# A change to a kernel

A Trainium2 kernel in raw Bass. Each change is traced through the code before it is run; then its result is given, and at the end why.

## The inputs

The reference program's inputs, by name, type and shape:

~~~text
x: float32 [64, 128, 512]
adj: float32 [64, 128, 128]
L0_gnn_n2e_q_w: float32 [512, 512]
L0_gnn_n2e_q_b: float32 [512]
L0_gnn_n2e_k_w: float32 [512, 512]
L0_gnn_n2e_k_b: float32 [512]
L0_gnn_n2e_v_w: float32 [512, 512]
L0_gnn_n2e_v_b: float32 [512]
L0_gnn_e2n_q_w: float32 [512, 512]
L0_gnn_e2n_q_b: float32 [512]
L0_gnn_e2n_k_w: float32 [512, 512]
L0_gnn_e2n_k_b: float32 [512]
L0_gnn_e2n_v_w: float32 [512, 512]
L0_gnn_e2n_v_b: float32 [512]
L0_gnn_norm1_g: float32 [512]
L0_gnn_norm1_b: float32 [512]
L0_gnn_norm2_g: float32 [512]
L0_gnn_norm2_b: float32 [512]
L0_gnn_norm3_g: float32 [512]
L0_gnn_norm3_b: float32 [512]
L0_gnn_ffn_w1: float32 [2048, 512]
L0_gnn_ffn_b1: float32 [2048]
L0_gnn_ffn_w2: float32 [512, 2048]
L0_gnn_ffn_b2: float32 [512]
~~~

## The kernel

This version passes the check below. Parts that the changes do not touch are left out, as marked.

~~~python
from contextlib import ExitStack
import concourse.bass as bass
from concourse import mybir
P = 128
D = 512
C = D // P
B = 64
T = B * P
GB = 4
GT = GB * P
NG = B // GB
H = 8
HD = D // H
FF = 4 * D
FC = FF // P
# ... lines 16 to 21 left out
F16 = mybir.dt.float16
# ... lines 23 to 36 left out
NORM_TILES = {"dve_scratch": [P, 2 + GB], "moments": [P, GB, 2], "spread": [P, GB], "rstd": [P, GB]}
def wait(engine, semaphore, value):
    if isinstance(value, int) and value <= 0:
        return
    engine.wait_ge(semaphore, value)
# ... lines 42 to 61 left out
class Shared:
    def __init__(self, nc, ctx):
        def sb(n, shape, dtype=F32):
            return ctx.enter_context(nc.sbuf_tensor(n, shape, dtype))
        def sem(n):
            return ctx.enter_context(nc.semaphore(n))
        self.weight_hi = {w: sb(f"weight_{w}_hi", [P, C, D], F32R) for w in "vkq"}
        self.weight_lo = {w: sb(f"weight_{w}_lo", [P, C, D], F32R) for w in "vkq"}
        self.source_raw = sb("source_raw", [P, C, GT])
        self.source_hi = [sb(f"source_hi{p}", [P, C, GT], F32R) for p in range(2)]
        self.source_lo = [sb(f"source_lo{p}", [P, C, GT], F32R) for p in range(2)]
        self.bias_row = sb("bias_row", [P, D])
# ... lines 74 to 84 stand in the diff
        self.feed_forward = {n: sb(f"ffn_{n}", shape) for n, shape in {"bias_1": [P, FC], "stats": [P, GB, 6], **NORM_TILES}.items()}
        self.proj_bank, self.score_bank = (
            [ctx.enter_context(nc.psum_tensor(f"{n}{i}", [P, 512], F32)) for i in range(count)]
# ... lines 88 to 94 stand in the diff
            def sb(n, shape, dtype=F32R):
                return reused.enter_context(nc.sbuf_tensor(n, shape, dtype))
            def block_of(n):
                return sb(f"{n}_hi", [P, C, D]), sb(f"{n}_lo", [P, C, D])
# ... lines 99 to 109 left out
        self.pieces = []
# ... lines 111 to 122 left out
    def load(self, sp, n):
        wait(sp, self.ready, n - 1)
        half = self.raw[:, 2 * (n % 2):2 * (n % 2) + 2, :]
        sp.dma_start(half, self.pieces[n][0]).then_inc(self.arrived[n % 2], 16)
    def high(self, act, n):
        act.wait_ge(self.arrived[n % 2], 16 * (n // 2 + 1))
        half = self.raw[:, 2 * (n % 2):2 * (n % 2) + 2, :]
        self.nc.scalar.copy(self.pieces[n][1], half).then_inc(self.hi_ready, 1)
    def low(self, dve, n):
        _, hi, lo = self.pieces[n]
# ... lines 133 to 139 stand in the diff
    def ends(group):
        return isinstance(group, int) and group == last_group
    def opens(group):
        return isinstance(group, int) and group % NG == 0 and group < last_group
    def below(group, count):
        return isinstance(group, int) and group < count
    def at(group, value):
        return isinstance(group, int) and group == value
# ... lines 148 to 151 left out
    def sb(n, shape, dtype, where):
        return where.enter_context(nc.sbuf_tensor(f"att_{n}", shape, dtype))
    def sem(n):
        return ctx.enter_context(nc.semaphore(f"att_{n}"))
    def bank(n):
        return ctx.enter_context(nc.psum_tensor(f"att_{n}", [P, 512], F32))
# ... lines 158 to 166 stand in the diff
    stats = small["stats"]
    dve_scratch, moments, spread, rstd = (small[n] for n in NORM_TILES)
    with ExitStack() as early:
        weight_raw = {w: sb(f"weight_{w}_raw", [P, C, D], F32, early) for w in "vkq"}
    with ExitStack() as reused:
# ... lines 172 to 180 left out
        adj = sb("adj", [P, GB, P], F32, reused)
        mask = sb("mask", [P, GB, P], F32, reused)
        probs = sb("probs", [P, UNIT, P], F32, reused)
        p_hi = sb("p_hi", [P, UNIT, P], F16, reused)
        p_lo = sb("p_lo", [P, UNIT, P], F16, reused)
        pt_hi = sb("pt_hi", [P, UNIT, P], F16, reused)
# ... lines 187 to 192 stand in the diff
    tokens_in = [sem(f"tokens_in{u}") for u in range(C)]
    source_in, bias_v_in = m.source_in, m.bias_row_in
    weight_hi, weight_lo = sem("weight_hi"), sem("weight_lo")
    first_source_in, first_weight_in = ([sem(f"first_{w}_in{c}") for c in range(C)] for w in ("source", "weight"))
    zeroed, sp_steps = sem("zeroed"), sem("sp_steps")
    source_hi_ready, source_ready = m.source_hi_ready, m.source_ready
    query_hi_ready, query_ready = sem("query_hi_ready"), sem("query_ready")
    key_half_ready = sem("key_half_ready")
    projected, proj_hi_ready, proj_split = sem("projected"), sem("proj_hi_ready"), sem("proj_split")
    v_middle_ready, values_ready = sem("v_middle_ready"), sem("values_ready")
    mask_ready = sem("mask_ready")
    scored, masked, exped = sem("scored"), sem("masked"), sem("exped")
    p_hi_ready, p_lo_ready, hi_turned, lo_turned = sem("p_hi_ready"), sem("p_lo_ready"), sem("hi_turned"), sem("lo_turned")
    weighed, inverted = sem("weighed"), sem("inverted")
# ... lines 207 to 213 stand in the diff
    query_view = passes[1]["query_source"].rearrange("(c p) t -> p c t", p=P)
    residual_view = residual.rearrange("(b p) d -> p b d", p=P)
    out_view = [p["out_features"].rearrange("(c p) t -> p c t", p=P) for p in passes]
    out_tokens_view = passes[1]["out_tokens"].rearrange("(b p) d -> p b d", p=P)
# ... lines 218 to 223 left out
    def pass_of(group, own):
        return group // NG if isinstance(group, int) else own
    def pair(data, u):
        return data[:, :, u * P:(u + 1) * P]
    def weight_in(sp, n, w):
        sp.dma_start(weight_raw[w][:], passes[n]["w" + w].rearrange("(c p) n -> p c n", p=P)).then_inc(weights_in[w], 16)
    def value_bias_in(sp, n):
        sp.dma_start(bias_v[:], row(passes[n]["bv"])).then_inc(bias_v_in, 16)
    def load_source(sp, g, own):
# ... lines 233 to 240 stand in the diff
        n = pass_of(g, own)
        sp.dma_start(pair(tokens, u), residual_view[:, bass.ds((g - n * NG) * GB, GB), u * P:(u + 1) * P]).then_inc(tokens_in[u], 16)
    def turn_probabilities(sp, n):
        wait(sp, weighed, n)
        sp.sem_inc(sp_steps, 1)
        sp.wait_ge(p_hi_ready, 2 * n + 2)
        sp.sem_inc(sp_steps, 1)
        sp.dma_start_transpose(pt_hi[:], p_hi[:].rearrange("p j i -> p (j i)")).then_inc(hi_turned, 16)
# ... lines 249 to 258 stand in the diff
        sp.dma_start(out_tokens_view[:, bass.ds((g - NG) * GB, GB), :], total[parity][:]).then_inc(tokens_out, 16)
    @block.sync
    def _(sp):
        value_weights = passes[0]["wv"].rearrange("(c p) n -> p c n", p=P)
        for c in range(C):
            sp.dma_start(source_raw[:, c, :], source_view[0][:, c, 0:GT]).then_inc(first_source_in[c], 16)
# ... lines 265 to 271 stand in the diff
            sp.dma_start(tile, data).then_inc(constants_in, 16)
        sp.dma_start(adj[:], passes[0]["adjacency"][:, 0:GB, :]).then_inc(adj_in, 16)
        load_source(sp, 1, 0)
        value_bias_in(sp, 0)
# ... lines 276 to 284 stand in the diff
                following = g + 1 - after * NG
                sp.wait_ge(mask_ready, g + 1)
                sp.dma_start(adj[:], passes[after]["adjacency"][:, bass.ds(following * GB, GB), :]).then_inc(adj_in, 16)
# ... lines 288 to 291 left out
            if own == 1 and after == 1:
                sp.wait_ge(query_ready, C * (g + 1 - NG))
                sp.dma_start(query_raw[:], query_view[:, :, bass.ds((g + 1 - NG) * GT, GT)]).then_inc(query_in, 16)
            if after == 2:
                sp.wait_ge(query_ready, C * NG)
                for n in range(2):
# ... lines 298 to 312 stand in the diff
                sp.wait_ge(biased, C * NG)
# ... lines 314 to 338 stand in the diff
            act.wait_ge(first_source_in[c], 16)
            nc.scalar.copy(source_hi[0][:, c, :], source_raw[:, c, :]).then_inc(source_hi_ready, 1)
            act.wait_ge(first_weight_in[c], 16)
            nc.scalar.copy(wh["v"][:, c, :], weight_raw["v"][:, c, :]).then_inc(weight_hi, 1)
        def weights_high(n, w):
            act.wait_ge(weights_in[w], 16 * n + (0 if w == "v" else 16))
            for c in range(C):
# ... lines 346 to 352 stand in the diff
            act.wait_ge(projected, n + 1)
            nc.scalar.copy(v_part[parity][0][:, b, :], value_bank(g, b)[:]).then_inc(proj_hi_ready, 1)
        def key_high(g, own, u):
            act.wait_ge(projected, key_place(g, u) + 1)
            nc.scalar.activation(k_hi[0:HD, 0, :], key_bank(u)[0:HD, :], ACT.Identity,
                                 bias=bias_k[own][0:HD, u:u + 1]).then_inc(key_half_ready, 1)
            nc.scalar.activation(k_hi[HD:P, 1, :], key_bank(u)[HD:P, :], ACT.Identity,
                                 bias=bias_k[own][HD:P, u:u + 1]).then_inc(proj_hi_ready, 1)
# ... lines 361 to 387 left out
        def body(g, parity, before, own, after):
            if ends(g):
                n = C * g - 1
                for h in range(2):
                    exponentials(n, 1, h)
# ... lines 393 to 398 stand in the diff
                first = starts(g) and u == 0
                if u == 2 and own != after:
                    act.wait_ge(projected, value_place(g, 3) + 1)
                    if after == 1:
# ... lines 403 to 414 left out
                key_high(g, own, u)
                query_high(g, own, u)
# ... lines 417 to 433 stand in the diff
                    value_high(g + 1, 1 - parity, u - 2)
            if own != after and after == 1:
# ... lines 436 to 438 left out
        over_passes(body)
    def inverse_spread(pool, g):
# ... lines 441 to 447 stand in the diff
        nc.gpsimd.memset(pool_scratch[:], 0.0).then_inc(zeroed, 1)
        pool.wait_ge(zeroed, 6)
        def value_low(g, parity, b):
# ... lines 451 to 453 left out
            nc.gpsimd.tensor_tensor(v_part[parity][2][:, b, :], v_rest[:, b % 2, :], v_part[parity][1][:, b, :],
                                    ALU.subtract).then_inc(values_ready, 1)
# ... lines 456 to 460 left out
        def split_source(g, parity, chunks):
            for c in chunks:
                pool.wait_ge(source_hi_ready, C * g + C + c + 1)
                nc.gpsimd.tensor_tensor(source_lo[1 - parity][:, c, :], source_raw[:, c, :],
                                        source_hi[1 - parity][:, c, :].bitcast(F32), ALU.subtract).then_inc(source_ready, 1)
        def add_bias(g, u):
            pool.wait_ge(tokens_in[u], 16 * g + 16)
            nc.gpsimd.tensor_tensor(pair(tokens, u), pair(tokens, u),
                                    bias_v[:, u * P:(u + 1) * P].rearrange("p (o d) -> p o d", o=1).to_broadcast([P, GB, P]),
                                    ALU.add).then_inc(biased, 1)
        value_low(0, 0, 0)
        pool.wait_ge(bias_v_in, 16)
# ... lines 473 to 481 stand in the diff
            add_bias(g, 2)
            if not starts(g):
                inverse_spread(pool, g - 1)
            value_low(g, parity, 3)
# ... lines 486 to 502 stand in the diff
        nc.vector.reciprocal(row_inverse[:, u % 2, :], row_sum[:, u % 2, :]).then_inc(inverted, 1)
        dve.wait_ge(inverted, n + 1)
# ... lines 505 to 512 stand in the diff
            b, column = j // 2, u * P + (j % 2) * HD
            here = slice(column, column + HD)
            last = nc.vector.scalar_tensor_tensor(total[parity][:, b, here], out_bank[:, j * HD:(j + 1) * HD],
                                                  row_inverse[:, u % 2, j:j + 1], tokens[:, b, here], ALU.mult, ALU.add)
        last.then_inc(summed, 1)
# ... lines 518 to 525 left out
    def _(dve):
# ... lines 527 to 530 left out
        def weights_low(n, w, chunks=range(C)):
            for c in chunks:
                dve.wait_ge(weight_hi, C * (3 * n + "vkq".index(w)) + c + 1)
                nc.vector.tensor_tensor(wl[w][:, c, :], weight_raw[w][:, c, :], wh[w][:, c, :].bitcast(F32),
                                        ALU.subtract).then_inc(weight_lo, 1)
        for c in range(C):
            dve.wait_ge(source_hi_ready, c + 1)
            nc.vector.tensor_tensor(source_lo[0][:, c, :], source_raw[:, c, :], source_hi[0][:, c, :].bitcast(F32),
                                    ALU.subtract).then_inc(source_ready, 1)
# ... lines 540 to 546 stand in the diff
            wait(dve, values_ready, GB * g + b - 1)
            nc.vector.tensor_tensor(v_rest[:, b % 2, :], value_bank(g, b)[:], v_part[parity][0][:, b, :],
                                    ALU.subtract).then_inc(proj_split, 1)
# ... lines 550 to 577 left out
        def first_queries():
            for c in range(C):
                dve.wait_ge(query_hi_ready, c + 1)
                nc.vector.tensor_tensor(query_lo[:, c, :], query_raw[:, c, :], query_hi[:, c, :].bitcast(F32),
                                        ALU.subtract).then_inc(query_ready, 1)
        def body(g, parity, before, own, after):
            if ends(g):
                n = C * g - 1
                mask_and_maximum(n, None)
                for h in range(2):
# ... lines 588 to 593 stand in the diff
                first = starts(g) and u == 0
                if first:
# ... lines 596 to 599 left out
                if u == 0:
                    dve.wait_ge(adj_in, 16 * g + 16)
                    wait(dve, masked, UNIT * C * g)
                    nc.vector.tensor_scalar(mask[:], adj[:], 0.0, MASKED, ALU.is_le, ALU.mult).then_inc(mask_ready, 1)
                    if not first:
                        value_rest(g, parity, 1)
                elif u < C - 1:
# ... lines 607 to 614 stand in the diff
                key_low(g, own, u)
                query_low(g, own, u)
                if u == 2 and own != after:
                    if after == 1:
                        weights_low(1, "v")
                    else:
                        feed_forward.low(dve, 0)
                        feed_forward.low(dve, 1)
                if u < 2:
                    if not starts(g):
# ... lines 625 to 641 stand in the diff
            pe.wait_ge(values_ready, GB * g + GB)
        wait(pe, summed, n)
        pe.wait_ge(hi_turned, 16 * (n + 1))
        pe.wait_ge(lo_turned, 16 * (n + 1))
        for j in range(UNIT):
# ... lines 647 to 651 left out
            for i, (p, value) in enumerate(products):
                last = nc.tensor.matmul(out, p, value, start=(i == 0), stop=(i == len(products) - 1))
        last.then_inc(weighed, 1)
    @block.tensor
    def _(pe):
        def parts(a, b):
            return ((a[0], b[0]), (a[0], b[1]), (a[1], b[0]))
        def project(place, bank, products, chunks=range(C)):
            if chunks[0] == 0:
                wait(pe, proj_split, place - PROJ_BANKS + 1)
            for c in chunks:
                for i, (stationary, moving) in enumerate(products(c)):
# ... lines 664 to 670 stand in the diff
            for c in range(C):
                if opens(g) and b == 0:
                    if starts(g):
                        pe.wait_ge(source_ready, c + 1)
# ... lines 675 to 682 stand in the diff
            x = [s[parity] for s in (source_hi, source_lo)]
            project(key_place(g, u) + skipped(g, u), key_bank(u), lambda c: parts([w[:, c, u * P:(u + 1) * P] for w in (wh["k"], wl["k"])],
                                                                  [s[:, c, :] for s in x]))
        def queries(g, parity, own, u):
            if u == 0:
                if own == 1:
                    pe.wait_ge(query_ready, C * (g - NG) + C)
# ... lines 690 to 693 left out
                                                                      [s[:, c, :] for s in x]))
# ... lines 695 to 701 stand in the diff
                b = 2 * h + i
                products = parts([q[:, b * P:(b + 1) * P] for q in (q_hi, q_lo)],
                                 [k[:, :, b * P:(b + 1) * P] for k in (k_hi, k_lo)])
                for n, (q, k) in enumerate(products):
                    last = nc.tensor.matmul(
# ... lines 707 to 711 left out
        def body(g, parity, before, own, after):
            if ends(g):
                return
            for u in range(C):
                keys(g, parity, own, u)
# ... lines 717 to 757 stand in the diff
def feed_forward_pass(nc, ctx, m, block, weights, attention, source, nodes, x, b2, node_gain, node_shift, gain, shift, out):
    def starts(group):
        return isinstance(group, int) and group == 0
    def ends(group):
        return isinstance(group, int) and group == NG
    def whole(group):
        return not (isinstance(group, int) and group >= NG - 1)
    def sem(n):
# ... lines 766 to 772 stand in the diff
    bias_1 = m.feed_forward["bias_1"]
    pool_scratch = m.pool_scratch
    dve_scratch, moments, spread, rstd = (m.feed_forward[n] for n in NORM_TILES)
    stats = m.feed_forward["stats"]
    up_bank = m.proj_bank[0:2]
    down_bank = m.score_bank + m.proj_bank[2:4]
    tokens_in = sem("tokens_in")
    source_in, source_hi_ready, source_ready = m.source_in, m.source_hi_ready, m.source_ready
    x_in, x_shifted = sem("x_in"), sem("x_shifted")
    before = 2 * NG
# ... lines 783 to 785 left out
    spread_ready, rstd_ready, centred = sem("spread_ready"), sem("rstd_ready"), sem("centred")
    gained, topped = sem("gained"), sem("topped")
    node_rows_in, bias_joined, scaled = sem("node_rows_in"), sem("bias_joined"), sem("scaled")
    stored, last_stored = sem("stored"), sem("last_stored")
    source_view = source.rearrange("(c p) t -> p c t", p=P)
    nodes_view = nodes.rearrange("(b p) d -> p b d", p=P)
    x_view = x.rearrange("(b p) d -> p b d", p=P)
    out_view = out.rearrange("(b p) d -> p b d", p=P)
    AHEAD = 4
# ... lines 795 to 824 stand in the diff
                load_source(g + 1)
            if not starts(g):
                wait(sp, topped, GB * (g - 1))
                sp.dma_start(x_tile[:], x_view[:, bass.ds((g - 1) * GB, GB), :]).then_inc(x_in, 16)
                if ends(g):
                    for b in range(GB):
                        sp.wait_ge(centred, GB * (g - 1) + b + 1)
# ... lines 832 to 843 left out
    def _(act):
# ... lines 845 to 848 left out
        def body(g, parity):
            for c in range(FC):
                act.wait_ge(raised, FC * g + c + 1)
                wait(act, hidden_ready, FC * g + c - 1)
                nc.scalar.activation(hidden[:, c % 2, :], up_bank[c % 2][:], ACT.Gelu,
                                     bias=bias_1[:, c:c + 1]).then_inc(activated, 1)
# ... lines 855 to 872 stand in the diff
        def finish():
            g = NG - 1
            pool.wait_ge(x_in, 16 * NG)
            for b in range(GB):
                nc.gpsimd.tensor_tensor(x_tile[:, b, :], x_tile[:, b, :], shift_row[:], ALU.add).then_inc(x_shifted, 1)
# ... lines 878 to 913 left out
    def _(dve):
# ... lines 915 to 961 left out
        def body(g, parity):
            for c in range(FC):
                if not ends(g):
                    dve.wait_ge(hidden_hi_ready, FC * g + c + 1)
                    nc.vector.tensor_tensor(hidden_lo[:, c % 2, :], hidden[:, c % 2, :], hidden_hi[:, c % 2, :].bitcast(F32),
                                            ALU.subtract).then_inc(hidden_ready, 1)
                if starts(g):
                    if AHEAD + c < len(weights.pieces):
# ... lines 970 to 977 stand in the diff
                        dve.wait_ge(lowered, GB * (g - 1) + b + 1)
                        dve.wait_ge(biased, GB * (g - 1) + b + 1)
                        nc.vector.tensor_tensor(tokens[:, b, :], down_bank[b][:], tokens[:, b, :], ALU.add).then_inc(summed, 1)
# ... lines 981 to 1006 left out
    def _(pe):
        for semaphore, value in attention["banks_free"]:
# ... lines 1009 to 1011 left out
        def up(g, parity, c):
# ... lines 1013 to 1020 left out
            for i, (w, s) in enumerate(products):
                last = nc.tensor.matmul(up_bank[c % 2][:], w, s, start=(i == 0), stop=(i == len(products) - 1))
            last.then_inc(raised, 1)
        def down(g, c):
# ... lines 1025 to 1029 left out
            for b in range(GB):
                products = parts([h[:, c % 2, b * P:(b + 1) * P] for h in (hidden_hi, hidden_lo)],
                                 [w[:, c % 4, :] for w in weights.w2[c // 4]])
                for i, (h, w) in enumerate(products):
                    last = nc.tensor.matmul(down_bank[b][:], h, w, start=(c == 0 and i == 0), stop=(c == FC - 1 and i == 2))
                if c == FC - 1:
                    last.then_inc(lowered, 1)
        def body(g, parity):
# ... lines 1038 to 1045 stand in the diff
                    attention["weigh_last"](pe, 2 + WEIGH.index(c))
                if c == 0 and not starts(g):
# ... lines 1048 to 1054 stand in the diff
        block = ctx.enter_context(nc.Block())
# ... lines 1056 to 1062 stand in the diff
    import numpy as np
    import concourse.bacc as bacc
# ... lines 1065 to 1071 left out
    x = np.ascontiguousarray(inputs["x"]).reshape(T, D)
    adj = np.asarray(inputs["adj"])
    arrays = {
        "x": x,
# ... lines 1076 to 1082 stand in the diff
            arrays[f"{side}_{p}_w"] = weights_t(f"{side}_{p}_w")
        for p in "qk":
            arrays[f"{side}_{p}_b"] = columns(f"{side}_{p}_b")
        arrays[f"{side}_v_b"] = vector(f"{side}_v_b")
# ... lines 1087 to 1096 left out
    scratch = {"edges_t": nc.dram_tensor("edges_t", (D, T), F32).ap(),
               "nodes_t": nc.dram_tensor("nodes_t", (D, T), F32).ap(),
               "nodes": nc.dram_tensor("nodes", (T, D), F32).ap()}
# ... lines 1100 to 1106 stand in the diff
    return result.results[0]["out"].reshape(B, P, D)
~~~

## The check

Each version is built for the chip and then run in the instruction-level simulator with its race detector on. The run must end, and the outputs must be finite and agree with the reference within bounds. A version can fail by a data race, a semaphore race, a deadlock, NaN or inf, wrong values, a read of memory that it has not written, or a refusal by the build. The simulator fills memory that was never written with NaN and refuses most reads of bytes that still belong to an earlier tile.

## Change 1, to the kernel above

~~~diff
--- before.py
+++ after.py
@@ -74,11 +74,11 @@
         self.gain_row = sb("gain_row", [P, D])
         self.shift_row = sb("shift_row", [P, D])
         self.normed = sb("normed", [P, GB, D])
-        self.turned = sb("turned", [P, 2, C, P])
+        self.turned = sb("turned", [P, C, 2, P])
         self.half = sb("minus_half", [P, GB])
         self.pool_scratch = sb("pool_scratch", [P, 4])
         self.attention = {n: sb(f"att_{n}", shape) for n, shape in {
-            "identity": [P, P], "bias_q0": [P, C], "bias_q1": [P, C], "bias_k0": [P, C], "bias_k1": [P, C],
+            "shift_by_mean": [P, GB], "bias_q0": [P, C], "bias_q1": [P, C], "bias_k0": [P, C], "bias_k1": [P, C],
             "gain0": [P, C], "gain1": [P, C], "shift0": [P, C], "shift1": [P, C],
             "minus_max": [P, UNIT], "row_sum": [P, 2, UNIT], "row_inverse": [P, 2, UNIT], "stats": [P, GB, C, 6],
             **NORM_TILES}.items()}
@@ -88,7 +88,7 @@
             for n, count in (("proj", PROJ_BANKS), ("score", 2)))
         self.source_in, self.source_hi_ready, self.source_ready = sem("source_in"), sem("source_hi_ready"), sem("source_ready")
         self.bias_row_in, self.norm_in = sem("bias_row_in"), sem("norm_in")
-        self.turned_out = [sem("turned_out0"), sem("turned_out1")]
+        self.turned_out = sem("turned_out")
 class FeedForwardWeights:
     def __init__(self, nc, ctx, m, w1, w2, b1):
         with ExitStack() as reused:
@@ -133,7 +133,7 @@
         dve.wait_ge(self.hi_ready, n + 1)
         half = self.raw[:, 2 * (n % 2):2 * (n % 2) + 2, :]
         self.nc.vector.tensor_tensor(lo, half, hi.bitcast(F32), ALU.subtract).then_inc(self.ready, 1)
-def attention_passes(nc, ctx, m, block, passes, feed_forward, nodes_features, residual, identity_in):
+def attention_passes(nc, ctx, m, block, passes, feed_forward, nodes_features, residual):
     last_group = 2 * NG
     def starts(group):
         return isinstance(group, int) and group == 0
@@ -158,9 +158,9 @@
     wh, wl, source_raw, source_hi, source_lo = m.weight_hi, m.weight_lo, m.source_raw, m.source_hi, m.source_lo
     bias_v, turned, half = m.bias_row, m.turned, m.half
     proj_bank, score_bank = m.proj_bank, m.score_bank
-    out_bank, turn_bank = bank("out"), bank("turn")
+    out_bank = bank("out")
     small = m.attention
-    identity, minus_max, row_sum, row_inverse = (small[n] for n in ("identity", "minus_max", "row_sum", "row_inverse"))
+    shift_by_mean, minus_max, row_sum, row_inverse = (small[n] for n in ("shift_by_mean", "minus_max", "row_sum", "row_inverse"))
     bias_q, bias_k, gain_column, shift_column = (
         [small[f"{w}{n}"] for n in range(2)] for w in ("bias_q", "bias_k", "gain", "shift"))
     pool_scratch = m.pool_scratch
@@ -187,6 +187,9 @@
         pt_lo = sb("pt_lo", [P, UNIT, P], F16, reused)
         tokens = sb("tokens", [P, GB, D], F32, reused)
         even_sum = sb("even_sum", [P, GB, D], F32, reused)
+        token_hi = sb("token_hi", [P, 2, D], F16, reused)
+        token_lo = sb("token_lo", [P, 2, D], F16, reused)
+    turned_hi, turned_lo = (data[:].bitcast(F16).rearrange("p (b c t) -> p b c t", b=2, c=C) for data in (m.gain_row, m.shift_row))
     total = [even_sum, m.normed]
     weights_in = {w: sem(f"weight_{w}_in") for w in "vkq"}
     constants_in, query_in, adj_in = sem("constants_in"), sem("query_in"), sem("adj_in")
@@ -207,7 +210,9 @@
     biased, summed, stats_ready, moments_ready = sem("biased"), sem("summed"), sem("stats_ready"), sem("moments_ready")
     spread_ready, rstd_ready = sem("spread_ready"), sem("rstd_ready")
     centred = sem("centred")
-    turned_ready, turned_copied = sem("turned_ready"), sem("turned_copied")
+    token_hi_ready, token_lo_ready = sem("token_hi_ready"), sem("token_lo_ready")
+    token_hi_turned, token_lo_turned = sem("token_hi_turned"), sem("token_lo_turned")
+    mean_scaled, turned_high, turned_whole = sem("mean_scaled"), sem("turned_high"), sem("turned_whole")
     turned_out = m.turned_out
     tokens_out = sem("tokens_out")
     source_view = [f.rearrange("(c p) t -> p c t", p=P) for f in (passes[0]["source"], passes[1]["source"], nodes_features)]
@@ -233,8 +238,7 @@
         sp.wait_ge(source_ready, C * g)
         n = pass_of(g, own)
         if n >= 1:
-            for s in turned_out:
-                sp.wait_ge(s, 32 * (g - NG + 1))
+            sp.wait_ge(turned_out, 32 * (g - NG + 1))
         sp.dma_start(source_raw[:], source_view[n][:, :, bass.ds((g - n * NG) * GT, GT)]).then_inc(source_in, 16)
     def load_tokens(sp, g, own, u):
         wait(sp, summed, C * (g - 1) + u + 1)
@@ -249,10 +253,23 @@
         sp.wait_ge(p_lo_ready, 2 * n + 2)
         sp.sem_inc(sp_steps, 1)
         sp.dma_start_transpose(pt_lo[:], p_lo[:].rearrange("p j i -> p (j i)")).then_inc(lo_turned, 16)
-    def store_turned(sp, g, own, b):
-        sp.wait_ge(turned_copied, GB * g + b + 1)
+    def turn_tokens(sp, g, q):
+        n = 2 * g + q
+        wait(sp, turned_whole, n)
+        sp.sem_inc(sp_steps, 1)
+        sp.wait_ge(token_hi_ready, n + 1)
+        sp.sem_inc(sp_steps, 1)
+        sp.dma_start_transpose(turned_hi.rearrange("p b c t -> p (b c) t"),
+                               token_hi[:].rearrange("p b d -> p (b d)")).then_inc(token_hi_turned, 16)
+        sp.wait_ge(token_lo_ready, n + 1)
+        sp.sem_inc(sp_steps, 1)
+        sp.dma_start_transpose(turned_lo.rearrange("p b c t -> p (b c) t"),
+                               token_lo[:].rearrange("p b d -> p (b d)")).then_inc(token_lo_turned, 16)
+    def store_turned(sp, g, own, q):
+        sp.wait_ge(turned_whole, 2 * g + q + 1)
         n = pass_of(g, own)
-        sp.dma_start(out_view[n][:, :, bass.ds((g - n * NG) * GT + b * P, P)], turned[:, b % 2]).then_inc(turned_out[b % 2], 16)
+        sp.dma_start(out_view[n][:, :, bass.ds((g - n * NG) * GT + q * 2 * P, 2 * P)],
+                     turned[:].rearrange("p c b t -> p c (b t)")).then_inc(turned_out, 16)
     def store_tokens(sp, g, parity):
         sp.wait_ge(centred, GB * g + GB)
         sp.sem_inc(sp_steps, 1)
@@ -265,7 +282,7 @@
             sp.dma_start(weight_raw["v"][:, c, :], value_weights[:, c, :]).then_inc(first_weight_in[c], 16)
         weight_in(sp, 0, "k")
         weight_in(sp, 0, "q")
-        for tile, data in ((identity[:], identity_in), (bias_q[0][:], passes[0]["bq"]), (bias_k[0][:], passes[0]["bk"]),
+        for tile, data in ((bias_q[0][:], passes[0]["bq"]), (bias_k[0][:], passes[0]["bk"]),
                            (bias_q[1][:], passes[1]["bq"]), (bias_k[1][:], passes[1]["bk"]),
                            (gain_column[0][:], passes[0]["gain"]), (shift_column[0][:], passes[0]["shift"]),
                            (gain_column[1][:], passes[1]["gain"]), (shift_column[1][:], passes[1]["shift"])):
@@ -276,9 +293,11 @@
         load_tokens(sp, 0, 0, 0)
         def body(g, parity, before, own, after):
             if ends(g):
-                store_turned(sp, g - 2, 1, GB - 1)
                 feed_forward.load_bias(sp)
                 turn_probabilities(sp, C * g - 1)
+                store_turned(sp, g - 2, 1, 0)
+                turn_tokens(sp, g - 2, 1)
+                store_turned(sp, g - 2, 1, 1)
                 return
             load_tokens(sp, g, own, 1)
             if not at(g, last_group - 1):
@@ -298,15 +317,14 @@
                     feed_forward.load(sp, n)
             if not starts(g):
                 turn_probabilities(sp, C * g - 1)
-            if not below(g, 2):
-                store_turned(sp, g - 2, own, 3)
             load_tokens(sp, g, own, 2)
             turn_probabilities(sp, C * g)
+            if not below(g, 2):
+                store_turned(sp, g - 2, (g - 2) // NG, 0)
+                turn_tokens(sp, g - 2, 1)
             load_tokens(sp, g, own, 3)
             load_source(sp, g + 2, own)
             turn_probabilities(sp, C * g + 1)
-            if not starts(g):
-                store_turned(sp, g - 1, before, 0)
             if own != after and after == 1:
                 sp.wait_ge(weight_lo, 4 * C)
                 sp.dma_start(query_raw[:], query_view[:, :, 0:GT]).then_inc(query_in, 16)
@@ -314,25 +332,30 @@
                 value_bias_in(sp, 1)
             if not at(g, last_group - 1):
                 load_tokens(sp, g + 1, after, 0)
+            turn_probabilities(sp, C * g + 2)
+            if not below(g, 2):
+                store_turned(sp, g - 2, (g - 2) // NG, 1)
             if not starts(g):
-                store_turned(sp, g - 1, before, 1)
-            turn_probabilities(sp, C * g + 2)
-            if not starts(g):
-                store_turned(sp, g - 1, before, 2)
+                turn_tokens(sp, g - 1, 0)
                 if before == 1:
                     store_tokens(sp, g - 1, 1 - parity)
             if after == 2:
                 for n in range(2, 4):
                     feed_forward.load(sp, n)
         over_passes(body)
-    def copy_turned(act, g, own, b):
-        own = pass_of(g, own)
-        act.wait_ge(turned_ready, GB * g + b + 1)
-        wait(act, turned_out[b % 2], 16 * (2 * g + b // 2))
+    def centre(act, g, parity, graphs):
+        act.wait_ge(mean_scaled, 2 * g + 2)
+        for b in graphs:
+            data = total[parity][:, b, :]
+            nc.scalar.activation(data, data, ACT.Identity, bias=shift_by_mean[:, b:b + 1], scale=rstd[:, b:b + 1]).then_inc(centred, 1)
+    def scale_turned(act, g, q):
+        n = 2 * g + q
+        own = g // NG
+        act.wait_ge(token_hi_turned, 16 * (n + 1))
+        wait(act, turned_out, 16 * n)
         for c in range(C):
-            last = nc.scalar.activation(turned[:, b % 2, c, :], turn_bank[:, c * P:(c + 1) * P], ACT.Identity,
-                                        bias=shift_column[own][:, c:c + 1], scale=gain_column[own][:, c:c + 1])
-        last.then_inc(turned_copied, 1)
+            nc.scalar.activation(turned[:, c, :, :], turned_hi[:, :, c, :], ACT.Identity, bias=shift_column[own][:, c:c + 1],
+                                 scale=gain_column[own][:, c:c + 1]).then_inc(turned_high, 1)
     @block.scalar
     def _(act):
         for c in range(C):
@@ -346,7 +369,7 @@
                 nc.scalar.copy(wh[w][:, c, :], weight_raw[w][:, c, :]).then_inc(weight_hi, 1)
         for w in "kq":
             weights_high(0, w)
-        act.wait_ge(constants_in, 9 * 16)
+        act.wait_ge(constants_in, 8 * 16)
         act.wait_ge(zeroed, 6)
         def value_high(g, parity, b):
             n = value_place(g, b)
@@ -393,6 +416,8 @@
                     probabilities_high(n, h)
                 feed_forward.high(act, 2)
                 feed_forward.high(act, 3)
+                scale_turned(act, g - 2, 0)
+                scale_turned(act, g - 2, 1)
                 return
             for u in range(C):
                 n = C * g + u - 1
@@ -417,17 +442,16 @@
                 if u < 2:
                     split_source(g, parity, range(2 * u, 2 * u + 2))
                 if u == 0 and not below(g, 2):
-                    copy_turned(act, g - 2, own, 3)
+                    scale_turned(act, g - 2, 0)
+                if u == 2 and not below(g, 2):
+                    scale_turned(act, g - 2, 1)
                 if u == 2 and not starts(g):
-                    copy_turned(act, g - 1, before, 0)
-                    copy_turned(act, g - 1, before, 1)
+                    centre(act, g - 1, 1 - parity, range(0, 2))
                 if u == 3:
+                    if not starts(g):
+                        centre(act, g - 1, 1 - parity, range(2, 4))
                     if own == 1 and after == 1:
                         split_queries(g + 1)
-                    if not starts(g):
-                        copy_turned(act, g - 1, before, 2)
-                    if at(g, last_group - 1):
-                        copy_turned(act, g - 1, before, 3)
                 if u < 2:
                     value_high(g, parity, u + 2)
                 elif not at(g, last_group - 1):
@@ -441,7 +465,23 @@
         pool_gate(pool, moments_ready, GB * g + GB, pool_scratch)
         nc.gpsimd.tensor_scalar(spread[:], moments[:, :, 1], EPS, None, ALU.add).then_inc(spread_ready, 1)
         pool.wait_ge(spread_ready, g + 1)
+        if not starts(g):
+            pool.wait_ge(centred, GB * g)
         nc.gpsimd.tensor_tensor(rstd[:], spread[:], half[:], ALU.pow).then_inc(rstd_ready, 1)
+        nc.gpsimd.tensor_scalar(shift_by_mean[:], moments[:, :, 0], -1.0, None, ALU.mult).then_inc(mean_scaled, 1)
+        pool.wait_ge(rstd_ready, g + 1)
+        pool.wait_ge(mean_scaled, 2 * g + 1)
+        nc.gpsimd.tensor_tensor(shift_by_mean[:], shift_by_mean[:], rstd[:], ALU.mult).then_inc(mean_scaled, 1)
+    def split_tokens(pool, g, parity, q):
+        n = 2 * g + q
+        pool.wait_ge(centred, GB * g + 2 * q + 2)
+        wait(pool, token_hi_turned, 16 * n)
+        wait(pool, token_lo_ready, n)
+        data = total[parity][:, 2 * q:2 * q + 2, :]
+        nc.gpsimd.tensor_copy(token_hi[:], data).then_inc(token_hi_ready, 1)
+        pool.wait_ge(token_hi_ready, n + 1)
+        wait(pool, token_lo_turned, 16 * n)
+        nc.gpsimd.tensor_tensor(token_lo[:], data, token_hi[:], ALU.subtract).then_inc(token_lo_ready, 1)
     @block.gpsimd
     def _(pool):
         nc.gpsimd.memset(half[:], -0.5).then_inc(zeroed, 1)
@@ -473,9 +513,12 @@
         add_bias(0, 0)
         def body(g, parity, before, own, after):
             if ends(g):
+                split_tokens(pool, g - 2, parity, 1)
                 return
             value_low(g, parity, 1)
             split_source(g, parity, range(0, 2))
+            if not below(g, 2):
+                split_tokens(pool, g - 2, parity, 1)
             add_bias(g, 1)
             value_low(g, parity, 2)
             split_source(g, parity, range(2, 4))
@@ -486,17 +529,23 @@
             if own == 1 and after == 1:
                 split_queries(g + 1)
             add_bias(g, 3)
+            if not starts(g):
+                split_tokens(pool, g - 1, 1 - parity, 0)
             if not at(g, last_group - 1):
                 value_low(g + 1, 1 - parity, 0)
                 if own != after:
                     pool.wait_ge(bias_v_in, 16 * after + 16)
                 add_bias(g + 1, 0)
         over_passes(body)
-    def centre(dve, g, parity):
-        dve.wait_ge(rstd_ready, g + 1)
-        for b in range(GB):
-            data = total[parity][:, b, :]
-            nc.vector.tensor_scalar(data, data, moments[:, b, 0:1], rstd[:, b:b + 1], ALU.subtract, ALU.mult).then_inc(centred, 1)
+    def complete_turned(dve, g, q):
+        n = 2 * g + q
+        own = g // NG
+        dve.wait_ge(token_lo_turned, 16 * (n + 1))
+        for c in range(C):
+            dve.wait_ge(turned_high, C * n + c + 1)
+            last = nc.vector.scalar_tensor_tensor(turned[:, c, :, :], turned_lo[:, :, c, :], gain_column[own][:, c:c + 1],
+                                                  turned[:, c, :, :], ALU.mult, ALU.add)
+        last.then_inc(turned_whole, 1)
     def add_weighed(dve, g, parity, own, u):
         n = C * g + u
         dve.wait_ge(exped, UNIT * (n + 1))
@@ -505,8 +554,7 @@
         dve.wait_ge(weighed, n + 1)
         dve.wait_ge(biased, n + 1)
         if u == 0:
-            wait(dve, centred, GB * (g - 1))
-            wait(dve, turned_ready, GB * (g - 1))
+            wait(dve, token_lo_ready, 2 * (g - 1))
             if own == 1:
                 wait(dve, tokens_out, 16 * (g - 1 - NG))
         for j in range(UNIT):
@@ -540,7 +588,7 @@
             weights_low(0, "v", range(c, c + 1))
         for w in "kq":
             weights_low(0, w)
-        dve.wait_ge(constants_in, 9 * 16)
+        dve.wait_ge(constants_in, 8 * 16)
         dve.wait_ge(zeroed, 6)
         def value_rest(g, parity, b):
             dve.wait_ge(proj_hi_ready, value_place(g, b) + 1)
@@ -588,6 +636,8 @@
                     probabilities_low(n, h)
                 feed_forward.low(dve, 2)
                 feed_forward.low(dve, 3)
+                complete_turned(dve, g - 2, 0)
+                complete_turned(dve, g - 2, 1)
                 return
             for u in range(C):
                 n = C * g + u - 1
@@ -607,8 +657,6 @@
                     value_rest(g, parity, u + 1)
                 elif not at(g, last_group - 1):
                     value_rest(g + 1, 1 - parity, 0)
-                if u == 2 and not starts(g):
-                    centre(dve, g - 1, 1 - parity)
                 if not first:
                     probabilities_low(n, 0)
                     probabilities_low(n, 1)
@@ -625,17 +673,13 @@
                         add_weighed(dve, g - 1, 1 - parity, before, u + 2)
                 else:
                     add_weighed(dve, g, parity, own, u - 2)
+                if u in (0, 2) and not below(g, 2):
+                    complete_turned(dve, g - 2, u // 2)
             if own != after and after == 1:
                 weights_low(1, "k")
                 weights_low(1, "q")
                 first_queries()
         over_passes(body)
-    def turn(pe, g, parity, b):
-        pe.wait_ge(centred, GB * g + b + 1)
-        wait(pe, turned_copied, GB * g + b)
-        for c in range(C):
-            last = nc.tensor.transpose(turn_bank[:, c * P:(c + 1) * P], total[parity][:, b, c * P:(c + 1) * P], identity[:])
-        last.then_inc(turned_ready, 1)
     def weigh(pe, g, parity, u):
         n = C * g + u
         if u == 0:
@@ -664,7 +708,7 @@
                     last = nc.tensor.matmul(bank[:], stationary, moving, start=(c == 0 and i == 0), stop=(c == C - 1 and i == 2))
             if chunks[-1] == C - 1:
                 last.then_inc(projected, 1)
-        def values(g, parity, own, b, midway=None):
+        def values(g, parity, own, b):
             if b == 0 and not starts(g):
                 pe.wait_ge(source_ready, C * g + C)
             x = [s[parity] for s in (source_hi, source_lo)]
@@ -675,8 +719,6 @@
                     pe.wait_ge(weight_lo, 3 * C * own + c + 1)
                 project(value_place(g, b), value_bank(g, b), lambda c: parts([s[:, c, b * P:(b + 1) * P] for s in x],
                                                                           [w[:, c, :] for w in (wh["v"], wl["v"])]), range(c, c + 1))
-                if midway is not None and c == 1:
-                    turn(pe, *midway)
         def keys(g, parity, own, u):
             if opens(g) and u == 0:
                 pe.wait_ge(weight_lo, 3 * C * own + 2 * C)
@@ -695,7 +737,7 @@
         def scores(g, u, h):
             if starts(g) and u == 0:
                 pe.wait_ge(zeroed, 6)
-                pe.wait_ge(constants_in, 9 * 16)
+                pe.wait_ge(constants_in, 8 * 16)
             if h == 0:
                 pe.wait_ge(proj_split, query_place(g, u) + 1)
             for i in range(2):
@@ -717,41 +759,33 @@
                 queries(g, parity, own, u)
                 if u >= 2:
                     weigh(pe, g, parity, u - 2)
-                    if u == 2 and not starts(g):
-                        turn(pe, g - 1, 1 - parity, 0)
                 elif not starts(g):
                     weigh(pe, g - 1, 1 - parity, u + 2)
-                if u == 0 and not below(g, 2):
-                    turn(pe, g - 2, parity, 3)
-                if u == 3 and not starts(g):
-                    turn(pe, g - 1, 1 - parity, 2)
                 if u < 2:
                     values(g, parity, own, u + 2)
                 elif not at(g, last_group - 1):
-                    values(g + 1, 1 - parity, after, u - 2, (g - 1, 1 - parity, 1) if u == 2 and not starts(g) else None)
-                if at(g, last_group - 1):
-                    if u == 2:
-                        turn(pe, g - 1, 1 - parity, 1)
-                    if u == 3:
-                        turn(pe, g - 1, 1 - parity, 3)
+                    values(g + 1, 1 - parity, after, u - 2)
                 scores(g, u, 0)
                 scores(g, u, 1)
         over_passes(body)
     final = last_group - 1
     def store_final_tokens(sp):
         store_tokens(sp, final, 1)
-        sp.wait_ge(turned_ready, GB * last_group)
+        sp.wait_ge(token_lo_ready, 2 * last_group)
         sp.wait_ge(tokens_out, 16 * NG)
     return {
         "weigh_last": lambda pe, u: weigh(pe, final, 1, u),
-        "turn": lambda pe, b: turn(pe, final, 1, b),
-        "copy_turned": lambda act, b: copy_turned(act, final, 1, b),
-        "store": lambda sp, b: store_turned(sp, final, 1, b),
+        "split_tokens": lambda pool, q: split_tokens(pool, final, 1, q),
+        "turn_tokens": lambda sp, q: turn_tokens(sp, final, q),
+        "scale_turned": lambda act, q: scale_turned(act, final, q),
+        "complete_turned": lambda dve, q: complete_turned(dve, final, q),
+        "store": lambda sp, q: store_turned(sp, final, 1, q),
         "store_tokens": store_final_tokens,
         "add_last": lambda dve, u: add_weighed(dve, final, 1, 1, u),
-        "centre": lambda dve: centre(dve, final, 1),
+        "centre": lambda act: centre(act, final, 1, range(GB)),
         "inverse_spread": lambda pool: inverse_spread(pool, final),
-        "early_tokens_stored": (tokens_out, 16 * (NG - 1)),
+        "early_tokens_free": ((tokens_out, 16 * (NG - 1)), (token_hi_turned, 32 * last_group), (token_lo_turned, 32 * last_group)),
+        "turned_whole": (turned_whole, 2 * last_group),
         "banks_free": ((proj_split, PROJ * last_group), (masked, UNIT * C * last_group)),
         "residual_biased": (biased, GB * last_group),
     }
@@ -766,7 +800,7 @@
         return ctx.enter_context(nc.semaphore(f"ffn_{n}"))
     source_raw, source_hi, source_lo = m.source_raw, m.source_hi, m.source_lo
     bias_2, node_gain_row, shift_row, half = m.bias_row, m.gain_row, m.shift_row, m.half
-    gain_row = m.turned[:, 0].rearrange("p c t -> p (c t)")
+    gain_row = m.turned[:, 0:2].rearrange("p c b t -> p (c b t)")
     x_tile = weights.raw
     hidden, hidden_hi, hidden_lo = weights.hidden, weights.hidden_hi, weights.hidden_lo
     tokens = m.normed
@@ -795,30 +829,34 @@
     LAST_MOMENTS = ((0, 0), (0, 1), (1, 0), (0, 2), (1, 1), (0, 3), (1, 2), (1, 3))
     WEIGH = (0, 2)
     CENTRE = 4
-    TURNS = 8
+    TURNS = (6, 8)
     SPLIT = 8
     @block.sync
     def _(sp):
         sp.wait_ge(*attention["residual_biased"])
         sp.dma_start(bias_2[:], row(b2)).then_inc(m.bias_row_in, 16)
+        def load_source(g):
+            wait(sp, source_ready, C * (before + g))
+            sp.wait_ge(m.turned_out, 32 * (NG + g + 1))
+            sp.dma_start(source_raw[:], source_view[:, :, bass.ds(g * GT, GT)]).then_inc(source_in, 16)
+        for n in range(AHEAD, len(weights.pieces) - 2):
+            weights.load(sp, n)
+            if n == AHEAD + 6:
+                attention["turn_tokens"](sp, 0)
+        attention["store"](sp, 0)
+        attention["turn_tokens"](sp, 1)
+        for n in range(len(weights.pieces) - 2, len(weights.pieces)):
+            weights.load(sp, n)
+        attention["store"](sp, 1)
+        sp.wait_ge(*attention["turned_whole"])
         for tile, data in ((node_gain_row[:], row(node_gain)), (shift_row[:], row(node_shift))):
             sp.dma_start(tile, data).then_inc(node_rows_in, 16)
-        def load_source(g):
-            wait(sp, source_ready, C * (before + g))
-            for s in m.turned_out:
-                sp.wait_ge(s, 32 * (NG + g + 1))
-            sp.dma_start(source_raw[:], source_view[:, :, bass.ds(g * GT, GT)]).then_inc(source_in, 16)
-        for n in range(AHEAD, len(weights.pieces)):
-            weights.load(sp, n)
-        for b in range(GB):
-            attention["store"](sp, b)
         attention["store_tokens"](sp)
         def body(g, parity):
             if isinstance(g, int) and g == 1:
                 sp.wait_ge(bias_joined, 1)
                 sp.wait_ge(weights.ready, len(weights.pieces))
-                for stores in m.turned_out:
-                    sp.wait_ge(stores, 32 * before)
+                sp.wait_ge(m.turned_out, 32 * before)
                 for tile, data in ((gain_row, row(gain)), (shift_row[:], row(shift))):
                     sp.dma_start(tile, data).then_inc(m.norm_in, 16)
             if whole(g) and not starts(g):
@@ -855,18 +893,23 @@
                 hidden_high(g, c)
                 if starts(g) and AHEAD + c < len(weights.pieces):
                     if AHEAD + c == len(weights.pieces) - 2:
-                        act.wait_ge(*attention["early_tokens_stored"])
+                        for semaphore, value in attention["early_tokens_free"]:
+                            act.wait_ge(semaphore, value)
                     weights.high(act, AHEAD + c)
                 if SPLIT <= c < SPLIT + C and whole(g):
                     if c == SPLIT:
                         act.wait_ge(source_in, 16 * (before + g) + 16)
                     nc.scalar.copy(source_hi[1 - parity][:, c - SPLIT, :], source_raw[:, c - SPLIT, :]).then_inc(source_hi_ready, 1)
-                if starts(g) and TURNS <= c < TURNS + GB:
-                    attention["copy_turned"](act, c - TURNS)
+                if starts(g) and c == CENTRE:
+                    attention["centre"](act)
+                if starts(g) and c in TURNS:
+                    attention["scale_turned"](act, TURNS.index(c))
         over_groups(act, body)
     @block.gpsimd
     def _(pool):
         attention["inverse_spread"](pool)
+        for q in range(2):
+            attention["split_tokens"](pool, q)
         pool.wait_ge(m.bias_row_in, 3 * 16)
         pool.wait_ge(node_rows_in, 2 * 16)
         nc.gpsimd.tensor_tensor(bias_2[:], bias_2[:], shift_row[:], ALU.add).then_inc(bias_joined, 1)
@@ -970,8 +1013,8 @@
                         weights.low(dve, AHEAD + c)
                     if c in WEIGH:
                         attention["add_last"](dve, 2 + WEIGH.index(c))
-                    if c == CENTRE:
-                        attention["centre"](dve)
+                    if c in TURNS:
+                        attention["complete_turned"](dve, TURNS.index(c))
                     continue
                 if c == 0:
                     for b in range(GB):
@@ -1038,8 +1081,6 @@
             for c in range(FC):
                 if not ends(g):
                     up(g, parity, c)
-                if starts(g) and TURNS <= c < TURNS + GB:
-                    attention["turn"](pe, c - TURNS)
                 if c > 0 and not ends(g):
                     down(g, c - 1)
                 if starts(g) and c in WEIGH:
@@ -1048,7 +1089,7 @@
                     down(g - 1, FC - 1)
         over_groups(pe, body)
         body(NG, 0)
-def build(nc, xt, x, adj_t, adj, ident, n2e, e2n, ffn, scratch, out):
+def build(nc, xt, x, adj_t, adj, n2e, e2n, ffn, scratch, out):
     with ExitStack() as ctx:
         m = Shared(nc, ctx)
         weights = FeedForwardWeights(nc, ctx, m, ffn["w1"], ffn["w2"], ffn["b1"])
@@ -1056,7 +1097,7 @@
         last_norm = attention_passes(nc, ctx, m, block, (
             {"source": xt, "adjacency": adj_t, "out_features": scratch["edges_t"], **n2e},
             {"source": scratch["edges_t"], "query_source": xt, "adjacency": adj, "out_features": scratch["nodes_t"],
-             "out_tokens": scratch["nodes"], **e2n}), weights, scratch["nodes_t"], x, ident)
+             "out_tokens": scratch["nodes"], **e2n}), weights, scratch["nodes_t"], x)
         feed_forward_pass(nc, ctx, m, block, weights, last_norm, scratch["nodes_t"], scratch["nodes"], x,
                           ffn["b2"], ffn["node_gain"], ffn["node_shift"], ffn["gain"], ffn["shift"], out)
 def kernel(**inputs):
@@ -1076,7 +1117,6 @@
         "x_t": np.ascontiguousarray(x.T),
         "adj_nodes": np.ascontiguousarray(adj.transpose(1, 0, 2)),
         "adj_edges": np.ascontiguousarray(adj.transpose(2, 0, 1)),
-        "identity": np.eye(P, dtype=np.float32),
     }
     for side, norm in (("n2e", "norm1"), ("e2n", "norm2")):
         for p in "qkv":
@@ -1100,7 +1140,7 @@
     def side(s):
         names = {"wq": "q_w", "wk": "k_w", "wv": "v_w", "bq": "q_b", "bk": "k_b", "bv": "v_b", "gain": "norm_g", "shift": "norm_b"}
         return {role: a[f"{s}_{n}"] for role, n in names.items()}
-    build(nc, a["x_t"], a["x"], a["adj_edges"], a["adj_nodes"], a["identity"], side("n2e"), side("e2n"),
+    build(nc, a["x_t"], a["x"], a["adj_edges"], a["adj_nodes"], side("n2e"), side("e2n"),
           {"w1": a["w1"], "b1": a["b1"], "w2": a["w2"], "b2": a["b2"],
            "node_gain": a["node_norm_g"], "node_shift": a["node_norm_b"], "gain": a["norm_g"], "shift": a["norm_b"]}, scratch, out)
     result = run_bass_kernel_spmd(nc, [{f"in_{n}": v for n, v in arrays.items()}], core_ids=[0])
~~~

### Trace

1. Hunks in order.
- Shared: `turned` becomes `[P, C, 2, P]`, `identity` goes, `shift_by_mean [P, GB]` comes, and `turned_out` becomes one semaphore.
- Attention: `turn_bank` goes. `token_hi`/`token_lo` F16 `[P, 2, D]` are added in `reused`. `turned_hi`/`turned_lo` are F16 views of `gain_row`/`shift_row`. Seven semaphores replace two.
- SP: `turn_tokens`, a new `store_turned` per half group, new placement; `constants_in` drops to 8.
- ACT: `centre` and `scale_turned`. Pool: mean product and `split_tokens`. DVE: `complete_turned`, changed guard in `add_weighed`. PE: every `turn` removed.
- Feed-forward: `TURNS = (6, 8)`, interleaved loads, later row loads, `early_tokens_free`, new `gain_row` view.

2. Views. `gain_row` is 512 fp32 = 2048 bytes = 1024 F16 = 2·4·128, so `b=2, c=4` fits. The transpose writes `[P, 8, P]` from `[P, 1024]`; `pt_hi`, with UNIT 8, has that shape. Block j = (b c) holds columns d of chunk c, so `turned_hi[:, :, c, :]` is `[P, 2, P]` and matches `turned[:, c, :, :]`. The store flattens (b t) into 256 columns at `q * 2 * P`, which are graphs 2q and 2q+1. The features land correctly.

3. Is `own = g // NG` an integer list index? `over_passes(body)` receives no engine, while `over_groups(act, body)` does, and `pass_of` accepts non-integers. The body of `over_passes` is left out. With no engine argument the printed form points to Python integers: NG = 16, groups 0 to 31, then the `ends` call at 32. `shift_column[g // NG]` then indexes 0 or 1. This remains a small uncertainty.

4. Turn order. Body g calls `turn_tokens(g-2, 1)` (n = 2g-3), then `turn_tokens(g-1, 0)` (n = 2g-2). Body 1 gives n=0, body 2 gives 1 and 2, body 31 gives 59 and 60, `ends` gives 61, and feed-forward gives 62 and 63. The sequence has no gap. Pool splits follow the same order. All transposes are on SP, so there is one stream; the Trainium skill's DMA page warns of two streams transposing together.

5. Can a transpose overwrite `turned_hi` while it is read? `wait(sp, turned_whole, n)` needs the preceding `complete_turned`, which itself waited for `turned_high` at `C*n+c+1`. ACT reads of hi and DVE reads of lo are both finished. For `turned`, ACT waits `turned_out` at `16*n`, so store n-1 has landed, and stores are serial, so one semaphore has no overlapping counts. Closed.

6. `token_hi` is rewritten after `token_hi_turned >= 16n` and `token_lo_ready >= n`; `token_lo` after `token_lo_turned >= 16n`. The subtract waits `token_hi_ready >= n+1`, the count that the copy of the same half supplies. F16 hi plus F16 lo keeps about 22 bits, so wrong values are not expected.

7. Removed wait: `centre` on DVE waited `rstd_ready`, which also kept DVE from rewriting `moments` under Pool's read. Pool now reads means in `inverse_spread(g)`. DVE writes moments of g+1 after `add_weighed(g+1, 3)`, in body g+2 at u=1. At u=0 of that body DVE ran `complete_turned(g, 0)`, waiting `token_lo_turned`, which follows `token_lo_ready`, `centred` and `mean_scaled`. For g=0: body 2, u=0, before u=1. For the last group, `ends` completes group 30 before the feed-forward moments. The order survives through this longer chain.

8. `rstd` and `shift_by_mean` are rewritten after `pool.wait_ge(centred, GB * g)`, so ACT's reads of the former group are over. ACT waits `mean_scaled >= 2g+2`, after the rstd write on which the second product waits.

9. `total` reuse: `add_weighed(g, 0)` waits `token_lo_ready >= 2(g-1)`, covering splits through g-2, hence its centring; `tokens_out` covers the stores. At g=2 this is 2, met by the splits of group 0.

10. Deadlock, middle body g=8. SP ends body 7 with `turn_tokens(6, 0)`, needing Pool's split after `add_bias(7, 3)` and ACT's centre at u=2. In body 8 ACT u=0 scales (6,0) and DVE u=0 completes it. Pool splits (6,1), needing `centred` 28 from body 7. SP, after unit 32, stores and turns (6,1); then ACT u=2 scales it and DVE u=2 completes it. `load_tokens(8, 3)` follows, so Pool's `add_bias(8, 3)` can continue. Every edge points backwards in time.

11. Tail: 16 pieces are suggested by 2-row halves of 8 blocks. ACT at c=4 centres group 31 after `weights.high(8)`; the former DVE `centre` sat at c=4, so moments cannot come later than DVE's c=4. SP turns half 0 after load 10, which needs `ready` 9 from DVE c=4. c=6 scales and completes it. Load 13 needs `ready` 12 (c=7), then store 0 and turn 1 serve c=8. Load 14 needs `ready` 13, from c=8, where `low(12)` precedes the completion. At c=10 ACT needs turned counts 32·32 = 1024 = 64·16, already issued. No cycle.

12. Row loads wait `turned_whole >= 64`, so the F16 views are dead before `node_gain`/`node_shift` arrive. The `gain_row` view takes 2·2·128 = 512 elements, loaded after `turned_out >= 1024`, which is 64 stores. `store_final_tokens` waits `token_lo_ready >= 64` before `normed` is reused.

13. Could `token_hi`/`token_lo` alias feed-forward bytes written before piece 14? They follow `even_sum`, whose guard also sat at the last two pieces, and the new guard adds both transposes. `low(14)` waits `hi_ready`. The block layout is left out; nothing printed shows an escape.

14. Legality: Pool touches only SBUF; ACT takes `[P, 1]` bias and scale; all eight constants are still counted, 8·16. The PE removals leave no waiter on `turned_ready` or `turned_copied`.

15. The riskiest new access is Pool's read of `moments` against DVE's next write, closed by `dve.wait_ge(token_lo_turned, 16 * (n + 1))` one unit earlier. Remaining doubt lies in the left-out overlay and `over_passes`. The forecast is a pass.

Verdict before the run: it passes the check (chance of passing: 77 in 100).

### Result

The version passed the check. It also gave the right result on a Trainium2 chip.

## Why change 1 passed

A near version failed with a data race:

~~~text
RaceCondition: Single-core race (core 0)
WRITE(att_token_hi) without proper synchronization with prior op READ(att_token_hi) which is Pool instruction #825, but this WRITE is only synchronized with Pool instructions through #824.
Prior Instruction I-8431 :  PL TensorTensor wait:S[att_token_lo_turned]>=960 out=[dt.float16@att_token_lo_set:[[1024, 128], [1, 1024]]] in=[dt.float32@att_even_sum_set:[[2048, 128], [1, 1024]], dt.float16@att_token_hi_set:[[1024, 128], [1, 1024]]] op=AluOpType.subtract  update:S[att_token_lo_ready]++1
[cut]
~~~

From that version to this one:

~~~diff
--- before.py
+++ after.py
@@ -477,4 +477,5 @@
         pool.wait_ge(centred, GB * g + 2 * q + 2)
         wait(pool, token_hi_turned, 16 * n)
+        wait(pool, token_lo_ready, n)
         data = total[parity][:, 2 * q:2 * q + 2, :]
         nc.gpsimd.tensor_copy(token_hi[:], data).then_inc(token_hi_ready, 1)
~~~

The place that could most easily break is the reuse of `token_hi` by successive Pool splits. In `split_tokens`, the subtract of half n reads `token_hi`, and the next half's `tensor_copy` rewrites it. The wait on `token_hi_turned` covers the DMA reader only: SP issues that transpose after `token_hi_ready`, before it waits for `token_lo_ready`, so its completion says nothing about the subtract. `centred` comes from ACT and does not cover it either. The line `wait(pool, token_lo_ready, n)` does, because the subtract itself increments `token_lo_ready`.

The near version lacked only that line. Its message names the reader: the subtract waiting `att_token_lo_turned>=960`, which is 16·60, so n = 60, group 30, half 0, with `even_sum` as input. The unsynchronised WRITE to `att_token_hi` is likely the copy of n = 61. In the printed Pool body, group 31 skips the work after `split_tokens(pool, g - 1, 1 - parity, 0)`, and the `ends` branch begins with the next split, so the two stand next to each other. With the line, that copy waits for a count of 61, which the n = 60 subtract supplies.

The rule comes from the message: program order on Pool alone does not order a write after an earlier Pool read for the checker. The passing version also gave the right result on the chip; the near version on a chip is not run.

The trace in hindsight. Step 6 decided it: "`token_hi` is rewritten after `token_hi_turned >= 16n` and `token_lo_ready >= n`" contains the exact line the near version lacked, though step 15 ranked the `moments` chain as riskier. One clause of step 10 is false: after unit 32 SP runs `store_turned` for half (6, 0) and `turn_tokens` for (6, 1), while the store of (6, 1) comes after unit 34; its conclusion does not change. The recount agrees, for example n = 59 and 60 in body 31, 61 at `ends`, and 1024 = 64·16 at piece 14. Step 3 rested on the left-out `over_passes`, step 7 on left-out writers of `moments`, step 11 on a suggested 16 pieces, and step 13 on the left-out overlay. The pass settles these doubts for the outcome: group indices work, no deadlock arises, and no overlay clash is met in the checker.

To carry over. When a change adds a split buffer that both a DMA and a later Pool instruction read, check that before the next Pool write Pool has a wait that covers the DMA, and a wait or an explicit drain that covers the Pool reader; the DMA's count does not cover the Pool reader when, as here, SP issues the DMA before it waits for that reader.
